# A change to a kernel

A Trainium2 kernel in Tile. Each change is traced through the code before it is run; then its result is given, and at the end why.

## The kernel

This version passes the check below. Parts that the changes do not touch are left out, as marked.

~~~python
from contextlib import ExitStack
import concourse.bass as bass
import concourse.tile as tile
from concourse import mybir
from concourse.bass import ds
from concourse.masks import make_identity
from concourse._compat import with_exitstack
F32 = mybir.dt.float32
BF16 = mybir.dt.bfloat16
I32 = mybir.dt.int32
U32 = mybir.dt.uint32
AF = mybir.ActivationFunctionType
ALU = mybir.AluOpType
AX = mybir.AxisListType
PSUM = bass.MemoryType.PSUM
DRAM = bass.MemoryType.DRAM
P = 128
LN_EPS = 1e-5
NORM_EPS = 1e-12
GRP = 4
COLS = 8
RUN = 32
SUB = 18
def n_chunks(items, bins):
    return (items + bins * (P - 1)) // P
@with_exitstack
def gps_kernel(ctx: ExitStack, tc: tile.TileContext, x, src, dst, ew, wqkvT, bqkv, wprojT, bproj,
               temp, gate_w, gate_b, wpack, b2, gamma, beta, out):
    nc = tc.nc
    N, C = x.shape
    H = temp.shape[1]
    D = C // H
    NE = gate_w.shape[1]
    ROW = wpack.shape[1]
    KC = C // P
    FF = next(f for f in range(P, 8192, P) if KC * f + (f // P) * C + f // P == ROW)
    NF = FF // P
    EP, EC = src.shape
    NT = (N + P - 1) // P
    CHM = n_chunks(2 * N, NE)
    SCALE = float(D) ** 0.25
    ND = D // 2 + 1
    NQ = ND * D
    FW = NQ + D + 1
    HH = P // D
    NF2 = H // HH
    FPC = P // D
    NJ = (ND - 1) // FPC
    MAIN = (ND - 1) * D
    TAIL = FW - MAIN
    KG0 = NF2 * TAIL
    KS0 = KG0 + NF2 * P
    HD = D // 2
    assert MAIN == 512 and NJ * FPC == ND - 1 and KS0 + NF2 <= 512
    NS = EC // COLS
    HC = COLS // 2
    LIST = SUB * P
    BROW = LIST + RUN
    NROW = 2 * NT * BROW + P * RUN
    assert EC == NS * COLS and NT <= 64 and EP < P and EP > 96 and N < 2 ** 13
    assert C == KC * P and HH * D == P and NF2 == KC and GRP * P == 512
    def rows_of(t):
        return min(P, N - t * P)
    groups = [list(range(g, min(g + GRP, NT))) for g in range(0, NT, GRP)]
    def rows_dma(eng, dram, sb, g, store):
        full = [t for t in g if rows_of(t) == P]
        if full:
            d = dram[full[0] * P:(full[-1] + 1) * P, :].rearrange("(t p) c -> p t c", p=P)
            s = sb[:, :len(full), :]
            eng.dma_start(d, s) if store else eng.dma_start(s, d)
        for t in g:
            r = rows_of(t)
            if r < P:
                d, s = dram[t * P:t * P + r, :], sb[:r, t - g[0], :]
                eng.dma_start(d, s) if store else eng.dma_start(s, d)
    const = ctx.enter_context(tc.tile_pool(name="const", bufs=1))
    dram = ctx.enter_context(tc.tile_pool(name="dram", bufs=1, space=DRAM))
    big = ctx.enter_context(tc.tile_pool(name="big", bufs=1))
    xn_d = dram.tile([N, C], F32, name="xn_d")
    xb_d = dram.tile([NT * P, C], F32, name="xb_d")
    es_d = [dram.tile([2 * NROW], F32, name=f"es{i}_d") for i in range(2)]
    ln_d = dram.tile([1 + NT * P, C], F32, name="ln_d")
    ys_d = dram.tile([1 + 2 * NT * P + P, C], F32, name="ys_d")
    WROW = ROW + C
    wp_d = dram.tile([NE * P, WROW], F32, name="wp_d")
    hold = big.tile([P, GRP * len(groups), C], F32, name="hold")
    acc = big.tile([P, NT, C], F32, name="acc")
    def early(o, dtype=F32):
        return acc.rearrange("p t c -> p (t c)")[:, o * EC:(o + 1) * EC].bitcast(dtype)
    srci, dstl, ewf, tmpi, lanf, dstf = (early(i, t) for i, t in enumerate((I32, I32, F32, I32, F32, F32)))
    nc.sync.dma_start(srci[:EP], src)
    nc.scalar.dma_start(dstl[:EP], dst)
    nc.scalar.dma_start(ewf[:EP], ew)
    ident = const.tile([P, P], F32, name="ident")
    make_identity(nc, ident)
    ones = const.tile([P, P], F32, name="ones")
    nc.vector.memset(ones, 1.0)
    before = const.tile([P, P], F32, name="before")
    nc.gpsimd.affine_select(out=before, in_=ones, pattern=[[1, P]], base=0, channel_multiplier=-1,
                            compare_op=ALU.is_gt, fill=0.0)
    iota = const.tile([P, P], F32, name="iota")
    nc.gpsimd.iota(iota, pattern=[[1, P]], base=0, channel_multiplier=0,
                   allow_small_or_imprecise_dtypes=True)
    pidx = const.tile([P, 1], F32, name="pidx")
    nc.gpsimd.iota(pidx, pattern=[[0, 1]], base=0, channel_multiplier=1,
                   allow_small_or_imprecise_dtypes=True)
    zeros = const.tile([P, 512], F32, name="zeros")
    nc.vector.memset(zeros, 0.0)
    wq = acc[:, NT - 2 * 3:, :].rearrange("p t c -> p (t c)").rearrange("p (k f) -> p k f", k=KC)
    bq = acc[:, NT - 3 * 3:NT - 2 * 3, :].rearrange("p t c -> p (t c)")
    nc.sync.dma_start(wq, wqkvT.rearrange("(k p) f -> p k f", p=P))
    wp = const.tile([P, KC, C], F32, name="wp")
    nc.sync.dma_start(wp, wprojT.rearrange("(k p) f -> p k f", p=P))
    gw = const.tile([P, KC, NE], F32, name="gw")
    nc.sync.dma_start(gw, gate_w.rearrange("(k p) f -> p k f", p=P))
    def row_bcast(v, n, name, t=None):
        if t is None:
            t = const.tile([P, n], F32, name=name)
        nc.sync.dma_start(t, bass.AP(tensor=v.tensor, offset=v.offset, ap=[[0, P], [1, n]]))
        return t
    row_bcast(bqkv, 3 * C, "bq", bq)
    bp = row_bcast(bproj, C, "bp")
    gb = row_bcast(gate_b, NE, "gb")
    gam = row_bcast(gamma, C, "gam")
    bet = row_bcast(beta, C, "bet")
    fac = const.tile([P, 2, H], F32, name="fac")
    nc.sync.dma_start(fac[:, 0], bass.AP(tensor=temp.tensor, offset=temp.offset, ap=[[0, P], [1, H]]))
    nc.vector.tensor_scalar(fac[:, 0], fac[:, 0], SCALE, None, op0=ALU.mult)
    nc.vector.memset(fac[:, 1], SCALE)
    eps = const.tile([P, 2, H], F32, name="eps")
    nc.vector.memset(eps[:, 0], NORM_EPS / SCALE)
    nc.vector.memset(eps[:, 1], NORM_EPS)
    NTE = NT + (-NT) % GRP
    ohall = const.tile([P, NTE, 2, NE], BF16, name="ohall")
    nc.gpsimd.memset(ohall, 0.0)
    rankm = const.tile([P, NT, 2], F32, name="rankm")
    nc.vector.memset(rankm, 0.0)
    top = const.tile([P, NT, 2], F32, name="top")
    nc.vector.memset(top, 0.0)
    WBUF = 4
    assert WBUF < CHM <= 512
    widx = const.tile([P, CHM], I32, name="widx")
    gidx = const.tile([P, CHM], I32, name="gidx")
    sidx = const.tile([P, CHM], I32, name="sidx")
    jidx = const.tile([P, CHM], F32, name="jidx")
    nc.gpsimd.iota(jidx, pattern=[[1, CHM]], base=0, channel_multiplier=0,
                   allow_small_or_imprecise_dtypes=True)
    entry = const.tile([P, 2 * NT], F32, name="entry")
    nc.gpsimd.iota(entry, pattern=[[1, 2 * NT]], base=1, channel_multiplier=2 * NT,
                   allow_small_or_imprecise_dtypes=True)
    spill = const.tile([P, 1], F32, name="spill")
    nc.gpsimd.iota(spill, pattern=[[0, 1]], base=1 + 2 * NT * P, channel_multiplier=1,
                   allow_small_or_imprecise_dtypes=True)
    beforeb = const.tile([P, P], BF16, name="beforeb")
    nc.vector.tensor_copy(beforeb, before)
    onesb = const.tile([P, P], BF16, name="onesb")
    nc.vector.memset(onesb, 1.0)
    ctr = const.tile([P, D + D], F32, name="ctr")
# ... lines 159 to 162 left out
    pair = const.tile([P, ND - 1, D], F32, name="pair")
    c0 = ctr[:, :]
    nc.vector.tensor_tensor(
        pair, bass.AP(tensor=c0.tensor, offset=c0.offset, ap=[c0.ap[0], [0, ND - 1], [1, D]]),
        bass.AP(tensor=c0.tensor, offset=c0.offset, ap=[c0.ap[0], [1, ND - 1], [1, D]]), op=ALU.add)
    nc.vector.tensor_copy(pair[:, 0, :], ctr[:, :D])
    pairf = pair.rearrange("p d i -> p (d i)")
    idv = ident.rearrange("p (h c) -> p h c", c=D)
    half = const.tile([P, HH, HD], F32, name="half")
    nc.vector.tensor_add(half, idv[:, :, :HD], idv[:, :, HD:])
    headof = const.tile([P, HH], F32, name="headof")
    nc.vector.tensor_reduce(headof, idv, AX.X, ALU.add)
    headof2 = const.tile([P, HH], F32, name="headof2")
    nc.vector.tensor_reduce(headof2, ident.rearrange("p (a h c) -> p h a c", h=HH, c=HD), AX.XY, ALU.add)
    blk1 = const.tile([P, HH, D], F32, name="blk1")
    nc.vector.tensor_copy(blk1, headof[:, :, None].to_broadcast([P, HH, D]))
    s4 = const.tile([P, 1], F32, name="s4")
    nc.vector.memset(s4, SCALE ** 4)
    qT = [hold[:, GRP * g:GRP * (g + 1), :].rearrange("p t c -> p (t c)")
          .rearrange("p (k n) -> p k n", k=KC) for g in range(len(groups))]
    wsq = const.tile([P, NF2, NJ, P], F32, name="wsq")
    wtl = const.tile([NF2 * HH * HD, NF2, P], F32, name="wtl")
    wlin = const.tile([P, NF2, P], F32, name="wlin")
    wden = const.tile([P, NF2, P], F32, name="wden")
    wcol = const.tile([P, 2, NF2], F32, name="wcol")
    def stats(mv, i, src_ap, r, pool):
        st = pool.tile([P, 6], F32, name="bst", bufs=3)
        nc.vector.bn_stats(st[:r], src_ap)
        nc.vector.bn_aggr(mv[:r, i, :], st[:r])
    def transposed(pool, ps_pool, src_ap, r, name, ps_name):
        ps = ps_pool.tile([P, KC, P], F32, name=ps_name)
        for k in range(KC):
            nc.tensor.transpose(ps[:, k, :r], src_ap[:, k * P:(k + 1) * P], ident[:r, :r])
        t = pool.tile([P, KC, P], F32, name=name, bufs=2)
        nc.scalar.copy(t[:, :, :r], ps[:, :, :r])
        return t
    def features(pool, ext, h0, r):
        f = pool.tile([P, HH, FW], F32, name="feat", tag="feat", bufs=2)
        e = ext[:r, h0:h0 + HH, :]
        nc.vector.tensor_tensor(
            bass.AP(tensor=f.tensor, offset=f.offset,
                    ap=[[f.ap[0][0], r], [FW, HH], [D, ND], [1, D]]),
            bass.AP(tensor=e.tensor, offset=e.offset,
                    ap=[e.ap[0], [e.ap[1][0], HH], [0, ND], [1, D]]),
            bass.AP(tensor=e.tensor, offset=e.offset,
                    ap=[e.ap[0], [e.ap[1][0], HH], [1, ND], [1, D]]),
            op=ALU.mult)
        nc.scalar.copy(f[:r, :, NQ:NQ + D], e[:, :, 0:D])
        nc.scalar.copy(f[:r, :, NQ + D:FW], ones[:r, :HH].rearrange("p (h o) -> p h o", o=1))
        return f
    nodes = ctx.enter_context(ExitStack())
    edge = nodes.enter_context(tc.tile_pool(name="edge", bufs=1))
    pgn = nodes.enter_context(tc.tile_pool(name="pgnn", bufs=1, space=PSUM))
    dsti = edge.tile([P, NT, SUB], I32, name="dsti")
    lane = edge.tile([P, NT, SUB], F32, name="lane")
    wedge = edge.tile([P, NT, SUB], F32, name="wedge")
    okf = edge.tile([P, 1], F32, name="okf")
    flag = edge.tile([1, 1], I32, name="flag")
    per = 2 * NROW // P
    assert NROW * 2 == per * P
    for e in es_d:
        v = e.rearrange("(p n) -> p n", p=P)
        for o in range(0, per, 2048):
            n = min(2048, per - o)
            z = bass.AP(tensor=zeros.tensor, offset=zeros.offset,
                        ap=[zeros.ap[0], [0, n // 512], [1, 512]]) if n % 512 == 0 else None
            if z is not None:
                nc.gpsimd.dma_start(v[:, o:o + n].rearrange("p (a b) -> p a b", b=512), z)
            else:
                for q in range(o, o + n, 512):
                    m = min(512, o + n - q)
                    nc.gpsimd.dma_start(v[:, q:q + m], zeros[:, :m])
    srt = ExitStack()
    sp = srt.enter_context(tc.tile_pool(name="sort", bufs=1))
    spp = srt.enter_context(tc.tile_pool(name="sort_p", bufs=1, space=PSUM))
    if rows_of(NT - 1) < P:
        nc.sync.dma_start(xb_d[N:NT * P, :], zeros[:NT * P - N, :C])
    nc.sync.dma_start(ln_d[0:1, :], zeros[:1, :C])
    if rows_of(NT - 1) < P:
        r0 = rows_of(NT - 1)
        nc.sync.dma_start(ln_d[1:, :].rearrange("(p t) c -> p t c", t=NT)[r0:, NT - 1, :],
                          zeros[:P - r0, :C])
    binf = sp.tile([P, EC], F32, name="binf")
    rec = sp.tile([P, EC, 2], F32, name="rec")
# ... lines 247 to 254 left out
    rank = sp.tile([P, EC], F32, name="rank")
    pick = sp.tile([P, NS + 1], BF16, name="pick")
    isrow = sp.tile([P, 1], F32, name="isrow")
    nc.vector.tensor_scalar(isrow, pidx, float(EP), None, op0=ALU.is_equal)
    nc.vector.tensor_copy(pick, isrow.to_broadcast([P, NS + 1]))
    live = sp.tile([P, 1], F32, name="live")
    base = sp.tile([P, 1], F32, name="base")
    upper = sp.tile([P, 1], F32, name="upper")
    spare = sp.tile([P, 1], F32, name="spare")
    nc.vector.tensor_scalar(upper, pidx, 64.0, None, op0=ALU.is_ge)
    nc.vector.scalar_tensor_tensor(spare, upper, -64.0, pidx, op0=ALU.mult, op1=ALU.add)
    nc.vector.tensor_scalar(live, spare, float(NT), None, op0=ALU.is_lt)
    nc.vector.scalar_tensor_tensor(base, upper, float(NT), spare, op0=ALU.mult, op1=ALU.add)
    nc.vector.tensor_scalar(base, base, float(BROW), None, op0=ALU.mult)
    nc.vector.tensor_scalar(spare, pidx, float(RUN), float(2 * NT * BROW), op0=ALU.mult, op1=ALU.add)
    nc.vector.tensor_sub(base, base, spare)
    nc.vector.tensor_mul(base, base, live)
    nc.vector.tensor_add(base, base, spare)
    nc.vector.tensor_scalar(base, base, 2.0, None, op0=ALU.mult)
    nc.vector.tensor_scalar(live, live, -2.0, None, op0=ALU.mult)
    nc.vector.scalar_tensor_tensor(base, live, -float(LIST), base, op0=ALU.mult, op1=ALU.add)
    room = sp.tile([P, 1], F32, name="room")
    nc.vector.memset(room, float(LIST))
    OHB = 5
    ohs, ohfs, crows = [], [], []
    for i in range(OHB):
        ohs.append(sp.tile([P, COLS * NT + 16], BF16, name=f"oh{i}"))
        ohfs.append(sp.tile([P, COLS * NT + 16], F32, name=f"ohf{i}"))
        crows.append(sp.tile([P, 2, 64], BF16, name=f"crow{i}"))
        nc.gpsimd.memset(ohfs[i], 0.0)
        nc.gpsimd.memset(crows[i], 0.0)
    cum = spp.tile([P, 512], F32, name="cum")
    nc.tensor.matmul(cum, ones, zeros, start=True, stop=False, skip_group_check=True)
    rks, crs, ros, runs, idxs = {}, {}, {}, {}, {}
    def hot(s):
        oh = ohs[s % OHB]
        nc.vector.tensor_tensor(
            oh[:EP, :COLS * NT].rearrange("p (c b) -> p c b", b=NT),
            iota[:EP, None, :NT].to_broadcast([EP, COLS, NT]),
            binf[:EP, s * COLS:(s + 1) * COLS, None].to_broadcast([EP, COLS, NT]), op=ALU.is_equal)
        rk = spp.tile([P, COLS, NT], F32, name="rk", bufs=2)
        ohc = oh[:EP, :COLS * NT].rearrange("p (c b) -> p c b", b=NT)
        nc.tensor.matmul(rk, beforeb[:EP, :], ohc, start=True, stop=False, skip_group_check=True)
        for h in range(2):
            c0 = h * HC
            for k in range(1, HC):
                nc.tensor.matmul(rk[:, c0 + k:c0 + HC, :], onesb[:EP, :], ohc[:, c0:c0 + HC - k, :],
                                 start=False, stop=k == HC - 1, skip_group_check=True)
        rks[s] = rk
    def cast(s):
        nc.scalar.copy(ohfs[s % OHB][:EP, :COLS * NT], ohs[s % OHB][:EP, :COLS * NT])
    def counts(s):
        crow = crows[s % OHB]
        nc.scalar.copy(crow[96:, :, :NT],
                       rks[s][96:].rearrange("p (h c) b -> p h c b", h=2)[:, :, HC - 1, :])
        for lo, h, o in ((0, 0, 1), (0, 1, 1), (64, 0, 0), (64, 1, 1)):
            nc.tensor.matmul(cum[lo:lo + 64, s + o:NS + 1], crow[96:, h, :], pick[96:, s + o:], start=False,
                             stop=False, skip_group_check=True)
    def place(s):
        rk, oh = rks.pop(s), ohs[s % OHB]
        prod = sp.tile([P, COLS, NT], F32, name="prod", bufs=2)
        nc.vector.tensor_tensor(prod[:EP], rk[:EP],
                                oh[:EP, :COLS * NT].rearrange("p (c b) -> p c b", b=NT), op=ALU.mult)
        rs = rank[:EP, s * COLS:(s + 1) * COLS]
        nc.vector.tensor_reduce(rs, prod[:EP], AX.X, ALU.add)
        ohr = sp.tile([P, COLS, RUN], F32, name="ohr", bufs=2)
        nc.vector.tensor_tensor(ohr[:EP], iota[:EP, None, :RUN].to_broadcast([EP, COLS, RUN]),
                                rs[:, :, None].to_broadcast([EP, COLS, RUN]), op=ALU.is_equal)
        cr = sp.tile([P, COLS, RUN, 2], F32, name="cr", bufs=3)
        nc.gpsimd.tensor_tensor(cr[:EP], ohr[:EP, :, :, None].to_broadcast([EP, COLS, RUN, 2]),
                                rec[:EP, s * COLS:(s + 1) * COLS, None, :]
                                .to_broadcast([EP, COLS, RUN, 2]), op=ALU.mult)
        crs[s] = cr
    def collect(s):
        cr, ohf = crs.pop(s), ohfs[s % OHB]
        ro = spp.tile([P, 2 * RUN], F32, name="ro", bufs=2)
        for c in range(HC):
            for h in range(2):
                k = h * HC + c
                nc.tensor.matmul(ro[64 * h:64 * h + 64], ohf[:EP, k * NT:k * NT + 64],
                                 cr[:EP, k].rearrange("p r f -> p (r f)"), start=c == 0, stop=c == HC - 1,
                                 skip_group_check=True)
        ros[s] = ro
    def evict(s):
        run = sp.tile([P, 2 * RUN], F32, name="run", bufs=4)
        nc.scalar.copy(run, ros.pop(s))
        idx = sp.tile([P, 1], I32, name="idx", bufs=4)
        left = sp.tile([P, 1], F32, name="left", bufs=4)
        nc.scalar.activation(left, cum[:, s:s + 1], AF.Relu, scale=-1.0, bias=room)
        nc.scalar.activation(idx, left, AF.Identity, scale=live, bias=base)
        runs[s], idxs[s] = run, idx
    def scatter(s):
        e = es_d[s % 2]
        nc.gpsimd.indirect_dma_start(
            out=e.rearrange("(n k) -> n k", k=2 * RUN),
            out_offset=bass.IndirectOffsetOnAxis(ap=idxs.pop(s), axis=1), in_=runs.pop(s), in_offset=None)
    lns = {}
    def norm_load(g):
        xg = sp.tile([P, GRP, C], F32, name="xl", bufs=3)
        rows_dma(nc.sync, x, xg, g, False)
        mv = sp.tile([P, GRP, 2], F32, name="mvl", bufs=3)
        if rows_of(g[-1]) < P:
            nc.vector.memset(mv, 1.0)
        lns[g[0]] = xg, mv
    def norm_stats(t):
        xg, mv = lns[t - t % GRP]
        stats(mv, t % GRP, xg[:rows_of(t), t % GRP, :], rows_of(t), sp)
    def norm_out(g):
# ... lines 363 to 365 left out
        std = sp.tile([P, GRP], F32, name="std", bufs=2)
# ... lines 367 to 371 left out
        nb = sp.tile([P, GRP], F32, name="nb", bufs=2)
        nc.vector.scalar_tensor_tensor(nb[:, :n], mv[:, :n, 0], -1.0, std[:, :n], op0=ALU.mult,
                                       op1=ALU.mult)
        xo = sp.tile([P, GRP, C], F32, name="xo", bufs=2)
# ... lines 376 to 382 left out
    def piece():
        while pieces:
            try:
                next(pieces[0])
                return
            except StopIteration:
                pieces.pop(0)
    with tc.manual_schedule():
# ... lines 391 to 416 left out
        bad = sp.tile([P, 2], F32, name="bad")
        nc.vector.memset(bad, 0.0)
        top1 = sp.tile([P, 1], F32, name="top1")
# ... lines 420 to 422 left out
        nbad = spp.tile([P, 2], F32, name="nbad")
# ... lines 424 to 428 left out
    gp = nodes.enter_context(tc.tile_pool(name="gnn", bufs=1))
    def unpack(b0, n):
        parts = []
        for e in es_d:
            for h in range(2):
                t = gp.tile([P, 7, SUB, 2], F32, name="part", bufs=4)
# ... lines 435 to 441 left out
        both = gp.tile([P, 7, SUB], I32, name="both", bufs=2)
# ... lines 443 to 447 left out
    CHE = NT * SUB
# ... lines 449 to 451 left out
    def fetch(j):
        b, o = divmod(j, SUB)
        m = gp.tile([P, C], F32, name="msg", bufs=10)
        nc.gpsimd.indirect_dma_start(
            out=m, out_offset=None, in_=xn_d,
            in_offset=bass.IndirectOffsetOnAxis(ap=dsti[:, b, o:o + 1], axis=0))
        s = gp.tile([P, P], F32, name="sel", bufs=10)
        nc.vector.tensor_scalar(s, iota, lane[:, b, o:o + 1], wedge[:, b, o:o + 1], op0=ALU.is_equal,
                                op1=ALU.mult)
        msgs[j] = m, s
    def seg(n, ahead=8):
        state["owed"] += n
        while state["owed"] > 0:
# ... lines 465 to 476 left out
            if o == 0:
                state["ps"] = pgn.tile([P, C], F32, name="agg")
# ... lines 479 to 485 left out
    work = sums.enter_context(tc.tile_pool(name="work1", bufs=2))
    pgs = ExitStack()
    pgm = pgs.enter_context(tc.tile_pool(name="pa", bufs=1, space=PSUM))
    gram = pgm.tile([P, NF2 + 1, 512], F32, name="gram")
# ... lines 490 to 493 left out
    def qkv_load(g):
        xa = work.tile([P, GRP, C], F32, name="xa", bufs=2)
        rows_dma(nc.sync, xn_d, xa, g, False)
        xas[g[0]] = xa
    def qkv(t):
# ... lines 499 to 502 left out
        o = pgm.tile([P, 2, 512], F32, name="qkv")
# ... lines 504 to 510 left out
    def gram_tile(t, n):
        r, gi, i = rows_of(t), t // GRP, t % GRP
        o = qkvs.pop(t)
        qk = work.tile([P, 2 * H, D], F32, name="qk")
        nc.vector.tensor_add(qk[:r].rearrange("p h d -> p (h d)"), o[:r, 0, :2 * C], bq[:r, :2 * C])
        sq = work.tile([P, 2 * H, D], F32, name="sq", bufs=1)
        nc.scalar.activation(sq[:r], qk[:r], AF.Square)
        vt = work.tile([P, C], F32, name="vt")
# ... lines 519 to 522 left out
        nrm = work.tile([P, 2 * H], F32, name="nrm")
# ... lines 524 to 529 left out
        ext = work.tile([P, H, D + D // 2], F32, name="ext")
        nc.vector.tensor_mul(ext[:r, :, :D], qk[:r, H:, :], nrm[:r, H:, None].to_broadcast([r, H, D]))
        nc.scalar.copy(ext[:r, :, D:], ext[:r, :, :D // 2])
        kn = work.tile([P, C], F32, name="kn")
        nc.scalar.copy(kn[:r].rearrange("p (h d) -> p h d", d=D), ext[:r, :, :D])
        qn = work.tile([P, H, D], F32, name="qn")
        nc.vector.tensor_mul(qn[:r], qk[:r, :H, :], nrm[:r, :H, None].to_broadcast([r, H, D]))
        last = t == NT - 1
        for hf in range(NF2):
            f = features(work, ext, hf * HH, r)
            if hf == 0:
                tp = pgm.tile([P, KC, P], F32, name="tp")
# ... lines 542 to 570 left out
    with tc.If(fv > 0):
        with tc.tile_pool(name="all", bufs=1) as ap_, tc.tile_pool(name="all_p", bufs=1, space=PSUM) as app:
            s0 = ap_.tile([P, EC], I32, name="s0")
            d0 = ap_.tile([P, EC], I32, name="d0")
            w0 = ap_.tile([P, EC], F32, name="w0")
            f0 = ap_.tile([P, EC], F32, name="f0")
# ... lines 577 to 580 left out
            fsum = ap_.tile([P, C], F32, name="fsum")
            fcol = ap_.tile([P, 2, COLS], F32, name="fcol")
            icol = ap_.tile([P, COLS], I32, name="icol")
            with tc.For_i(0, NT, 1) as fb:
                nc.sync.dma_start(fsum, xb_d[ds(fb * P, P), :])
                with tc.For_i(0, EC, COLS) as fc:
# ... lines 587 to 589 left out
                    fp_ = app.tile([P, C], F32, name="fp_")
                    for k in range(COLS):
                        fm = ap_.tile([P, C], F32, name="fm", bufs=2)
# ... lines 593 to 595 left out
                        fs = ap_.tile([P, P], F32, name="fs", bufs=2)
# ... lines 597 to 603 left out
    work = sums.enter_context(tc.tile_pool(name="workw", bufs=1))
    gsum = work.tile([P, NF2 + 1, 512], F32, name="gsum")
    nc.scalar.copy(gsum, gram)
    pgs.close()
    with tc.tile_pool(name="pw", bufs=2, space=PSUM) as pw:
        conv = work.tile([P, NJ, D], F32, name="conv", bufs=1)
        for j in range(NJ):
            ps = pw.tile([P, P], F32, name="wps")
# ... lines 612 to 614 left out
        convt = work.tile([D, D], F32, name="convt", bufs=1)
        nc.vector.tensor_add(convt, ctr[:D, :D], ctr[:D, HD:HD + D])
        nc.vector.tensor_scalar(convt, convt, -0.5, None, op0=ALU.mult)
        spread = work.tile([TAIL, 2 * P], F32, name="spread", bufs=1)
# ... lines 619 to 624 left out
        def masked(o, ps, by, f):
            n = o.shape[0]
            nc.vector.scalar_tensor_tensor(
                o.rearrange("p (h c) -> p h c", c=D), ps.rearrange("p (h c) -> p h c", c=D), f,
                by[:n, :, None].to_broadcast([n, HH, D]), op0=ALU.mult, op1=ALU.mult)
        for hf in range(NF2):
            gT = work.tile([P, NJ + 1, P], F32, name="gT", bufs=1)
            for j in range(NJ):
                ps = pw.tile([P, P], F32, name="wps")
                nc.tensor.transpose(ps, gsum[:, hf, j * P:(j + 1) * P], ident)
                nc.scalar.copy(gT[:, j, :], ps)
            ps = pw.tile([P, P], F32, name="wps")
# ... lines 637 to 639 left out
            ps = pw.tile([P, P], F32, name="wps")
# ... lines 641 to 644 left out
            ps = pw.tile([P, P], F32, name="wps")
            nc.tensor.matmul(ps, spread[:, :P], gT[:TAIL, NJ, :], start=True, stop=True)
            masked(wtl[:, hf, :], ps, headof2, 0.5 / N)
            ps = pw.tile([P, P], F32, name="wps")
# ... lines 649 to 658 left out
    work = mixs.enter_context(tc.tile_pool(name="work3", bufs=2))
    pb = mixs.enter_context(tc.tile_pool(name="pb", bufs=1, space=PSUM))
    xbs = {}
    def base_load(gi):
        if gi < len(groups):
            xg = work.tile([P, GRP, C], F32, name="xg", bufs=2)
            g = groups[gi]
            nc.sync.dma_start(xg[:, :len(g), :], xb_d[g[0] * P:(g[-1] + 1) * P, :]
                              .rearrange("(t p) c -> p t c", p=P))
            xbs[gi] = xg
    def square(ps, w):
        sq = work.tile([P, 512], F32, name="sqf", bufs=10)
        nc.scalar.activation(sq[:, :w], ps[:, :w], AF.Square)
        return sq
    def start_group(gi):
        g = groups[gi]
        w = sum(rows_of(t) for t in g)
        ps = pb.tile([P, 512], F32, name="fp", bufs=4)
        for hf in range(NF2):
            nc.tensor.matmul(ps[hf * HH * HD:(hf + 1) * HH * HD, :w], half.rearrange("p h c -> p (h c)"),
                             qT[gi][:, hf, :w], start=True, stop=True)
        return dict(gi=gi, g=g, w=w, q=qT[gi], tail=square(ps, w), qf={}, rec={}, y={},
                    oT=work.tile([P, KC, 512], F32, name="oT"))
    def sums_of(G, hf, j):
        w, out = G["w"], []
        for h in range(HH):
            ps = pb.tile([P, 512], F32, name="fp", bufs=4)
            nc.tensor.matmul(ps[:, :w], pairf[h * D:(h + 1) * D, j * P:(j + 1) * P],
                             G["q"][h * D:(h + 1) * D, hf, :w], start=True, stop=True)
            out.append(square(ps, w))
        return out
    def apply(G, hf, j, f):
        w = G["w"]
        if j == 0:
            y = G["y"][hf] = pb.tile([P, 512], F32, name="y")
            o = hf * HH * HD
            nc.tensor.matmul(y[:, :w], wlin[:, hf, :], G["q"][:, hf, :w], start=True, stop=False,
                             skip_group_check=True)
            nc.tensor.matmul(y[:, :w], wtl[o:o + HH * HD, hf, :], G["tail"][o:o + HH * HD, :w],
                             start=False, stop=False, skip_group_check=True)
        y = G["y"][hf]
        for h in range(HH):
            nc.tensor.matmul(y[h * D:(h + 1) * D, :w], wsq[:, hf, j, h * D:(h + 1) * D],
                             f[h][:, :w], start=False, stop=j == NJ - 1, skip_group_check=True)
        if j == NJ - 1:
            nc.vector.scalar_tensor_tensor(G["oT"][:, hf, :w], y[:, :w], wcol[:, 0, hf:hf + 1],
                                           G["rec"][hf][:, :w], op0=ALU.add, op1=ALU.mult)
    def forms(G, hf):
        w = G["w"]
        den = pb.tile([P, 512], F32, name="den")
        nc.tensor.matmul(den[:, :w], wden[:, hf, :], G["q"][:, hf, :w], start=True, stop=True)
        t = G["qf"][hf] = work.tile([P, 512], F32, name="qf")
        nc.vector.scalar_tensor_tensor(t[:, :w], den[:, :w], wcol[:, 1, hf:hf + 1],
                                       G["q"][:, hf, :w], op0=ALU.add, op1=ALU.mult)
    def inverse(G, hf):
        w = G["w"]
        den = pb.tile([P, 512], F32, name="den")
        nc.tensor.matmul(den[:, :w], blk1.rearrange("p h c -> p (h c)"), G["qf"][hf][:, :w], start=True,
                         stop=True)
        t = G["rec"][hf] = work.tile([P, 512], F32, name="rec")
        nc.scalar.activation(t[:, :w], den[:, :w], AF.Identity, bias=s4)
        for c in range(0, w, P):
            nc.vector.reciprocal(t[:, c:min(c + P, w)], t[:, c:min(c + P, w)])
    def project(G, i):
        t = G["g"][i]
        r, xg = rows_of(t), xbs[G["gi"]]
        pj = pb.tile([P, C], F32, name="pj", tag="den")
# ... lines 726 to 731 left out
        if i == 0:
            G["mv"] = work.tile([P, GRP, 2], F32, name="mv")
            if rows_of(G["g"][-1]) < P:
                nc.vector.memset(G["mv"], 1.0)
        nc.vector.tensor_add(hold[:r, t, :], hold[:r, t, :], acc[:r, t, :])
        stats(G["mv"], i, hold[:r, t, :], r, work)
    tots = [const.tile([P, NE], F32, name="tot0")]
    nc.vector.memset(tots[0], 0.0)
    def gate(G):
        g, n, mv = G["g"], len(G["g"]), G["mv"]
        rstd = work.tile([P, GRP], F32, name="rstd")
# ... lines 743 to 746 left out
        nb = work.tile([P, GRP], F32, name="nb")
        nc.vector.scalar_tensor_tensor(nb[:, :n], mv[:, :n, 0], -1.0, rstd[:, :n], op0=ALU.mult,
                                       op1=ALU.mult)
        i8 = work.tile([P, GRP, 8], U32, name="i8")
        def normed(i):
            r, t = rows_of(g[i]), g[i]
            nc.scalar.activation(acc[:r, t, :], hold[:r, t, :], AF.Identity, scale=rstd[:r, i:i + 1],
                                 bias=nb[:r, i:i + 1])
        yield
        normed(0)
        for i, t in enumerate(g):
            r = rows_of(t)
            yield
            tp = pb.tile([P, KC, P], F32, name="tp", tag="gt")
            for k in range(KC):
                nc.tensor.transpose(tp[:, k, :r], acc[:r, t, k * P:(k + 1) * P], ident[:r, :r])
            xT = work.tile([P, KC, P], F32, name="xT", bufs=1)
            nc.scalar.copy(xT[:, :, :r], tp[:, :, :r])
            if i + 1 < n:
                normed(i + 1)
            if i == n - 1:
                rows = ln_d[1:, :].rearrange("(p t) c -> p t c", t=NT)
                for p0, p1, a, b in [(0, P, 0, n)] if r == P else [(0, P, 0, n - 1), (0, r, n - 1, n)]:
                    if a < b:
                        nc.sync.dma_start(rows[p0:p1, g[a]:g[b - 1] + 1, :], acc[p0:p1, g[a]:g[b - 1] + 1, :])
            yield
            lg = pb.tile([P, NE], F32, name="lg", tag="gt")
            for k in range(KC):
                nc.tensor.matmul(lg[:r], xT[:, k, :r], gw[:, k, :], start=k == 0, stop=k == KC - 1)
            ls = work.tile([P, NE], F32, name="ls")
            nc.vector.tensor_add(ls[:r], lg[:r], gb[:r])
            m8 = work.tile([P, 8], F32, name="m8")
# ... lines 779 to 782 left out
        i2 = work.tile([P, GRP, 2], F32, name="i2")
        for a, b in [(0, n)] if rows_of(g[-1]) == P else [(0, n - 1), (n - 1, n)]:
            if a < b:
                r = rows_of(g[b - 1])
                nc.vector.tensor_copy(i2[:r, a:b, :], i8[:r, a:b, 0:2])
                nc.vector.tensor_tensor(
                    ohall[:r, g[a]:g[b - 1] + 1, :, :],
                    iota[:r, None, None, :NE].to_broadcast([r, b - a, 2, NE]),
                    i2[:r, a:b, :, None].to_broadcast([r, b - a, 2, NE]), op=ALU.is_equal)
        yield
        rk = pb.tile([P, 2 * GRP + 1, NE], F32, name="rk", tag="gt")
        oh = ohall.rearrange("p t k e -> p (t k) e")[:, 2 * g[0]:, :]
        m = 2 * n
        nc.tensor.matmul(rk[:, :m + 1, :], beforeb, oh[:, 0:m + 1, :], start=True, stop=False,
                         skip_group_check=True)
        for k in range(1, m + 1):
            nc.tensor.matmul(rk[:, k:m + 1, :], onesb, oh[:, 0:m + 1 - k, :], start=False, stop=k == m,
                             skip_group_check=True)
        rt = work.tile([P, 2 * GRP + 1, NE], F32, name="rt", bufs=1)
        yield
        tot = const.tile([P, NE], F32, name=f"tot{len(tots)}")
        nc.vector.tensor_tensor(rt[:, :m + 1, :], rk[:, :m + 1, :],
                                tots[-1][:, None, :].to_broadcast([P, m + 1, NE]), op=ALU.add)
        nc.vector.tensor_copy(tot, rt[:, m, :])
        tots.append(tot)
        nc.vector.tensor_tensor(rt[:, :m, :], rt[:, :m, :], oh[:, :m, :], op=ALU.mult)
        nc.vector.tensor_reduce(rankm[:, g[0]:g[-1] + 1, :].rearrange("p t k -> p (t k)"), rt[:, :m, :],
                                AX.X, ALU.add)
    gates = []
    def tick():
        while gates:
            try:
                next(gates[0])
                return True
            except StopIteration:
                gates.pop(0)
        return False
    with tc.manual_schedule():
        base_load(0)
        state["dve"] = True
        prev = last = None
        for gi in range(len(groups)):
            G = start_group(gi)
            for hf in range(NF2):
                for j in range(NJ):
# ... lines 828 to 837 left out
                    if prev and 0 <= i < len(prev["g"]):
                        project(prev, i)
                        if i == len(prev["g"]) - 1:
                            gates.append(gate(prev))
                            xbs.pop(prev["gi"])
                            base_load(gi + 1)
# ... lines 844 to 846 left out
            xg, n = xbs[gi], len(G["g"])
            nc.vector.tensor_add(xg[:, :n, :], xg[:, :n, :], bp[:, None, :].to_broadcast([P, n, C]))
            prev = G
        apply(*last)
        for i in range(len(prev["g"])):
            project(prev, i)
        gates.append(gate(prev))
        while tick():
            seg(2)
        assert state["a"] == CHE
    mixs.close()
    nodes.close()
    NTP = 2 * NT
    with tc.tile_pool(name="list", bufs=1) as lp, tc.tile_pool(name="list_p", bufs=1, space=PSUM) as lpp, \
            tc.manual_schedule():
        nci = lp.tile([P, NE], I32, name="nci")
        nc.vector.tensor_scalar(nci, tots[-1], float(P - 1), None, op0=ALU.add)
        nc.vector.tensor_scalar(nci, nci, 7, None, op0=ALU.logical_shift_right)
        nchunk = lp.tile([P, NE], F32, name="nchunk")
        nc.vector.tensor_copy(nchunk, nci)
        cend = lp.tile([P, NE], F32, name="cend")
        nc.vector.tensor_tensor_scan(cend, nchunk, zeros[:, :NE], 0.0, op0=ALU.add, op1=ALU.add)
        base = lp.tile([P, NE], F32, name="base")
        nc.vector.tensor_sub(base, cend, nchunk)
        nc.vector.tensor_scalar(base, base, float(P), 1.0, op0=ALU.mult, op1=ALU.add)
        ob = lp.tile([P, NTP, NE], F32, name="ob")
        nc.vector.tensor_tensor(ob, ohall[:, :NT].rearrange("p t k e -> p (t k) e"),
                                base[:, None, :].to_broadcast([P, NTP, NE]), op=ALU.mult)
        slot = lp.tile([P, NTP], F32, name="slot")
        nc.vector.tensor_reduce(slot, ob, AX.X, ALU.add)
        sloti = lp.tile([P, NTP], I32, name="sloti")
        nc.vector.scalar_tensor_tensor(sloti, slot, -1.0, rankm.rearrange("p t k -> p (t k)"),
                                       op0=ALU.add, op1=ALU.add)
        hl = lp.tile([P, 2, NTP], I32, name="hl")
        nc.vector.tensor_scalar(hl[:, 0], sloti, 7, None, op0=ALU.logical_shift_right)
        nc.vector.tensor_scalar(hl[:, 1], sloti, P - 1, None, op0=ALU.bitwise_and)
        hlf = lp.tile([P, 2, NTP], F32, name="hlf")
        nc.vector.tensor_copy(hlf, hl)
        pl = lpp.tile([P, CHM], F32, name="pl")
        BAT = 14
        for c0 in range(0, NTP, BAT):
            w = min(BAT, NTP - c0)
            hi1 = lp.tile([P, BAT, CHM], F32, name="hi1", bufs=2)
            nc.vector.tensor_tensor(hi1[:, :w], jidx[:, None, :].to_broadcast([P, w, CHM]),
                                    hlf[:, 0, c0:c0 + w, None].to_broadcast([P, w, CHM]), op=ALU.is_equal)
            lo1 = lp.tile([P, BAT, P], F32, name="lo1", bufs=2)
            nc.vector.tensor_tensor(lo1[:, :w], iota[:, None, :].to_broadcast([P, w, P]),
                                    hlf[:, 1, c0:c0 + w, None].to_broadcast([P, w, P]), op=ALU.is_equal)
            dve = c0 // BAT % 2 == 1
            if dve:
                nc.vector.tensor_tensor(hi1[:, :w], hi1[:, :w], entry[:, c0:c0 + w, None]
                                        .to_broadcast([P, w, CHM]), op=ALU.mult)
            for c in range(w):
                if not dve:
                    nc.scalar.mul(hi1[:, c, :], hi1[:, c, :], entry[:, c0 + c:c0 + c + 1])
                nc.tensor.matmul(pl, lo1[:, c, :], hi1[:, c, :], start=c0 + c == 0, stop=c0 + c == NTP - 1)
            if c0 == 0:
                ge = lp.tile([P, CHM, NE], F32, name="ge")
                nc.vector.tensor_tensor(ge, jidx[:, :, None].to_broadcast([P, CHM, NE]),
                                        cend[:, None, :].to_broadcast([P, CHM, NE]), op=ALU.is_ge)
                ef = lp.tile([P, CHM], F32, name="ef")
                nc.vector.tensor_reduce(ef, ge, AX.X, ALU.add)
                nc.vector.tensor_scalar(ef, ef, float(NE - 1), float(P), op0=ALU.min, op1=ALU.mult)
                nc.vector.tensor_scalar(widx, ef, pidx, None, op0=ALU.add)
                same = lp.tile([P, CHM], F32, name="same")
                nc.vector.tensor_tensor(same[:, WBUF:], ef[:, WBUF:], ef[:, :CHM - WBUF], op=ALU.is_equal)
                nc.vector.scalar_tensor_tensor(same[:, WBUF:], same[:, WBUF:], float(NE * P), ef[:, WBUF:],
                                               op0=ALU.mult, op1=ALU.add)
                nc.vector.tensor_scalar(widx[:, WBUF:], same[:, WBUF:], pidx, None, op0=ALU.add)
        nc.vector.tensor_scalar(gidx, pl, 1.0, None, op0=ALU.add)
        nc.vector.tensor_scalar(gidx, gidx, 1, None, op0=ALU.logical_shift_right)
        none = lp.tile([P, CHM], F32, name="none")
        nc.vector.tensor_scalar(none, pl, 0.0, spill, op0=ALU.is_equal, op1=ALU.mult)
        nc.vector.tensor_tensor(sidx, none, pl, op=ALU.add)
    with tc.tile_pool(name="moe", bufs=3) as mp, tc.tile_pool(name="pm", bufs=2, space=PSUM) as pm, \
            tc.manual_schedule():
        W2 = KC * FF
        B1 = W2 + NF * C
        wts = [mp.tile([P, WROW], F32, name=f"wt{b}", bufs=1) for b in range(WBUF)]
        xcs, xTs, hTs, ycs = {}, {}, {}, {}
        def weights(j):
            nc.gpsimd.indirect_dma_start(
                out=wts[j % WBUF], out_offset=None, in_=wp_d,
                in_offset=bass.IndirectOffsetOnAxis(ap=widx[:, j:j + 1], axis=0),
                bounds_check=NE * P - 1, oob_is_err=False)
        def tokens(j):
            xcs[j] = mp.tile([P, C], F32, name="xc", bufs=8)
            nc.gpsimd.indirect_dma_start(
                out=xcs[j], out_offset=None, in_=ln_d,
                in_offset=bass.IndirectOffsetOnAxis(ap=gidx[:, j:j + 1], axis=0))
        def turn(j, k):
            if k == 0:
                xTs[j] = pm.tile([P, KC, P], F32, name="tp"), mp.tile([P, KC, P], F32, name="xcT")
            ps, t = xTs[j]
            nc.tensor.transpose(ps[:, k, :], xcs[j][:, k * P:(k + 1) * P], ident)
            if k == KC - 1:
                nc.scalar.copy(t, ps)
        def hidden(j, f):
            wt, xT = wts[j % WBUF], xTs[j][1]
            if f == 0:
                hTs[j] = mp.tile([P, NF, P], F32, name="hT", bufs=2)
            ph = pm.tile([P, P], F32, name="ph", bufs=4)
            for k in range(KC):
                nc.tensor.matmul(ph, wt[:, k * FF + f * P:k * FF + (f + 1) * P], xT[:, k, :], start=k == 0,
                                 stop=k == KC - 1)
            nc.scalar.activation(hTs[j][:, f, :], ph, AF.Relu, bias=wt[:, B1 + f:B1 + f + 1])
        def result(j, f):
            wt, hT = wts[j % WBUF], hTs[j]
            if f == 0:
                ycs[j] = pm.tile([P, C], F32, name="py"), mp.tile([P, C], F32, name="yc", bufs=4)
                nc.vector.tensor_add(xcs[j], xcs[j], wt[:, ROW:])
            py, yc = ycs[j]
            nc.tensor.matmul(py, hT[:, f, :], wt[:, W2 + f * C:W2 + (f + 1) * C], start=f == 0,
                             stop=f == NF - 1)
            if f == NF - 1:
                nc.vector.tensor_add(yc, py, xcs.pop(j))
                xTs.pop(j), hTs.pop(j)
        def back(j):
            nc.gpsimd.indirect_dma_start(
                out=ys_d, out_offset=bass.IndirectOffsetOnAxis(ap=sidx[:, j:j + 1], axis=0),
                in_=ycs.pop(j)[1], in_offset=None)
        for j in range(4):
            tokens(j)
            if j < WBUF - 1:
                weights(j)
        for k in range(KC):
            turn(0, k)
        nc.vector.tensor_sub(top[:, :, 1], top[:, :, 1], top[:, :, 0])
        nc.scalar.activation(top[:, :, 1], top[:, :, 1], AF.Exp)
        nc.vector.tensor_scalar(top[:, :, 0], top[:, :, 1], 1.0, None, op0=ALU.add)
        nc.vector.reciprocal(top[:, :, 0], top[:, :, 0])
        nc.vector.tensor_mul(top[:, :, 1], top[:, :, 1], top[:, :, 0])
        for j in range(CHM + 1):
            for f in range(NF):
                if j < CHM:
                    hidden(j, f)
                if j + 1 < CHM and f < KC:
                    turn(j + 1, f)
                lag, part = divmod(f + NF // 2, NF)
                if 0 <= j - 1 + lag < CHM:
                    result(j - 1 + lag, part)
                if f == 0 and j + 4 < CHM:
                    tokens(j + 4)
                if f == NF // 2 - 1:
                    if j + WBUF - 1 < CHM:
                        weights(j + WBUF - 1)
                    if j:
                        back(j - 1)
# ... lines 995 to 997 left out
    with tc.tile_pool(name="fin", bufs=2) as fp, tc.manual_schedule():
        ys = ys_d[1:1 + 2 * NT * P, :].rearrange("(p t k) c -> p t k c", t=NT, k=2)
        loads, outs = {}, {}
        def load(gi):
            g = groups[gi]
            y = loads[gi] = fp.tile([P, GRP, 2, C], F32, name="y2", bufs=4)
            for i, t in enumerate(g):
                if rows_of(t) < P:
                    nc.sync.dma_start(y[:rows_of(t), i], ys[:rows_of(t), t])
            full = [t for t in g if rows_of(t) == P]
            if full:
                nc.sync.dma_start(y[:, :len(full)], ys[:, full[0]:full[-1] + 1])
        def scaled(gi):
            y = loads[gi]
            for i, t in enumerate(groups[gi]):
                r = rows_of(t)
                nc.scalar.mul(y[:r, i, 0, :], y[:r, i, 0, :], top[:r, t, 0:1])
        def combine(gi):
            g, y = groups[gi], loads.pop(gi)
            n = len(g)
            z = fp.tile([P, GRP, C], F32, name="z", bufs=6)
            mv = fp.tile([P, GRP, 2], F32, name="mv", bufs=3)
# ... lines 1020 to 1028 left out
            rstd = fp.tile([P, GRP], F32, name="rstd", bufs=3)
# ... lines 1030 to 1032 left out
        def normed(gi):
            g, (z, mv, rstd) = groups[gi], outs[gi]
            n = len(g)
            nc.vector.reciprocal(rstd[:, :n], rstd[:, :n])
            nb = fp.tile([P, GRP], F32, name="nb", bufs=3)
            nc.vector.scalar_tensor_tensor(nb[:, :n], mv[:, :n, 0], -1.0, rstd[:, :n], op0=ALU.mult,
                                           op1=ALU.mult)
            for i, t in enumerate(g):
                r = rows_of(t)
                nc.scalar.activation(z[:r, i, :], z[:r, i, :], AF.Identity, scale=rstd[:r, i:i + 1],
                                     bias=nb[:r, i:i + 1])
                nc.gpsimd.tensor_tensor(z[:r, i, :], z[:r, i, :], gam[:r], op=ALU.mult)
        def finish(gi):
            g, z = groups[gi], outs.pop(gi)[0]
            n, r = len(g), rows_of(g[-1])
            for a, b, r in [(0, n, P)] if r == P else [(0, n - 1, P), (n - 1, n, r)]:
                if a < b:
                    nc.vector.tensor_add(z[:r, a:b, :], z[:r, a:b, :], hold[:r, g[a]:g[b - 1] + 1, :])
            rows_dma(nc.sync, out, z, g, True)
# ... lines 1052 to 1065 left out
def _edge_shape(n):
    p = next(p for p in range(P, 0, -1) if n % p == 0)
    return p, n // p
def kernel(x, src, dst, edge_weight, L0_mix_Wqkv, L0_mix_bqkv, L0_mix_Wproj, L0_mix_bproj,
# ... lines 1070 to 1081 left out
    wpack = np.concatenate([
        a["w1"].reshape(e, c // P, P, f).transpose(0, 2, 1, 3).reshape(e * P, -1),
        a["w2"].reshape(e, f // P, P, c).transpose(0, 2, 1, 3).reshape(e * P, -1),
        a["b1"].reshape(e, f // P, P).transpose(0, 2, 1).reshape(e * P, -1)], axis=1)
    ins = [
        ("x", a["x"]), ("src", a["src"].reshape(es)), ("dst", a["dst"].reshape(es)),
# ... lines 1088 to 1090 left out
        ("gamma", a["gamma"][None]), ("beta", a["beta"][None])]
    nc = bacc.Bacc("TRN2", target_bir_lowering=False, num_devices=1)
    arrays, args = {}, []
    for name, v in ins:
        v = np.ascontiguousarray(v)
        arrays[f"in_{name}"] = v
        args.append(nc.dram_tensor(f"in_{name}", v.shape, mybir.dt.from_np(v.dtype),
                                   kind="ExternalInput").ap())
    args.append(nc.dram_tensor("out_0", a["x"].shape, F32, kind="ExternalOutput").ap())
    with tile.TileContext(nc) as tc:
# ... lines 1101 to 1104 left out
~~~

## The check

Each version is built for the chip and then run in the instruction-level simulator with its race detector on. The run must end, and the outputs must be finite and agree with the reference within bounds. A version can fail by a data race, a semaphore race, a deadlock, NaN or inf, wrong values, a read of memory that it has not written, or a refusal by the build. The simulator fills memory that was never written with NaN and refuses most reads of bytes that still belong to an earlier tile. Tile gives a tile its slot at its first write; tiles of one tag take their slots in the order in which the code first writes them, while other ready work may be reordered; a deadlock over slots is found when the kernel is built.

## Change 1, to the kernel above

~~~diff
--- before.py
+++ after.py
@@ -137,13 +137,17 @@
     nc.vector.memset(rankm, 0.0)
     top = const.tile([P, NT, 2], F32, name="top")
     nc.vector.memset(top, 0.0)
-    WBUF = 4
+    WBUF = 6
+    CHL = (CHM + WBUF - 1) // WBUF
     assert WBUF < CHM <= 512
     widx = const.tile([P, CHM], I32, name="widx")
     gidx = const.tile([P, CHM], I32, name="gidx")
     sidx = const.tile([P, CHM], I32, name="sidx")
-    jidx = const.tile([P, CHM], F32, name="jidx")
-    nc.gpsimd.iota(jidx, pattern=[[1, CHM]], base=0, channel_multiplier=0,
+    jidx = const.tile([P, CHL * WBUF], F32, name="jidx")
+    nc.gpsimd.iota(jidx, pattern=[[1, CHL * WBUF]], base=0, channel_multiplier=0,
+                   allow_small_or_imprecise_dtypes=True)
+    jlane = const.tile([P, CHL, WBUF], F32, name="jlane")
+    nc.gpsimd.iota(jlane, pattern=[[1, CHL], [0, WBUF]], base=0, channel_multiplier=0,
                    allow_small_or_imprecise_dtypes=True)
     entry = const.tile([P, 2 * NT], F32, name="entry")
     nc.gpsimd.iota(entry, pattern=[[1, 2 * NT]], base=1, channel_multiplier=2 * NT,
@@ -857,6 +861,15 @@
     mixs.close()
     nodes.close()
     NTP = 2 * NT
+    wtp = ctx.enter_context(tc.tile_pool(name="wts", bufs=1))
+    wts = [acc.rearrange("p t c -> p (t c)")[:, b * WROW:(b + 1) * WROW] for b in range(WBUF - 1)]
+    wts.append(wtp.tile([P, WROW], F32, name="wt"))
+    assert (WBUF - 1) * WROW <= NT * C
+    def weights(j):
+        nc.gpsimd.indirect_dma_start(
+            out=wts[j % WBUF], out_offset=None, in_=wp_d,
+            in_offset=bass.IndirectOffsetOnAxis(ap=widx[:, j:j + 1], axis=0),
+            bounds_check=NE * P - 1, oob_is_err=False)
     with tc.tile_pool(name="list", bufs=1) as lp, tc.tile_pool(name="list_p", bufs=1, space=PSUM) as lpp, \
             tc.manual_schedule():
         nci = lp.tile([P, NE], I32, name="nci")
@@ -882,12 +895,24 @@
         nc.vector.tensor_scalar(hl[:, 1], sloti, P - 1, None, op0=ALU.bitwise_and)
         hlf = lp.tile([P, 2, NTP], F32, name="hlf")
         nc.vector.tensor_copy(hlf, hl)
+        held = lp.tile([P, CHL * WBUF], F32, name="held")
+        nc.vector.tensor_scalar(held, jidx, cend[:, NE - 1:NE], None, op0=ALU.is_lt)
+        lanes = lp.tile([P, 3, WBUF], F32, name="lanes")
+        nc.vector.tensor_reduce(lanes[:, 0], held.rearrange("p (i l) -> p l i", l=WBUF), AX.X, ALU.add)
+        nc.vector.tensor_tensor_scan(lanes[:, 1], lanes[:, 0], zeros[:, :WBUF], 0.0, op0=ALU.add, op1=ALU.add)
+        nc.vector.tensor_sub(lanes[:, 2], lanes[:, 1], lanes[:, 0])
+        cidx = lp.tile([P, CHL, WBUF], F32, name="cidx")
+        nc.vector.tensor_tensor(cidx, jlane, lanes[:, 2][:, None, :].to_broadcast([P, CHL, WBUF]), op=ALU.add)
+        cidx = cidx.rearrange("p i l -> p (i l)")
+        full = lp.tile([P, CHL * WBUF], F32, name="full")
+        nc.vector.scalar_tensor_tensor(full, cidx, 1.0, held, op0=ALU.add, op1=ALU.mult)
+        nc.vector.tensor_scalar(full, full, -1.0, None, op0=ALU.add)
         pl = lpp.tile([P, CHM], F32, name="pl")
         BAT = 14
         for c0 in range(0, NTP, BAT):
             w = min(BAT, NTP - c0)
             hi1 = lp.tile([P, BAT, CHM], F32, name="hi1", bufs=2)
-            nc.vector.tensor_tensor(hi1[:, :w], jidx[:, None, :].to_broadcast([P, w, CHM]),
+            nc.vector.tensor_tensor(hi1[:, :w], full[:, None, :CHM].to_broadcast([P, w, CHM]),
                                     hlf[:, 0, c0:c0 + w, None].to_broadcast([P, w, CHM]), op=ALU.is_equal)
             lo1 = lp.tile([P, BAT, P], F32, name="lo1", bufs=2)
             nc.vector.tensor_tensor(lo1[:, :w], iota[:, None, :].to_broadcast([P, w, P]),
@@ -902,7 +927,7 @@
                 nc.tensor.matmul(pl, lo1[:, c, :], hi1[:, c, :], start=c0 + c == 0, stop=c0 + c == NTP - 1)
             if c0 == 0:
                 ge = lp.tile([P, CHM, NE], F32, name="ge")
-                nc.vector.tensor_tensor(ge, jidx[:, :, None].to_broadcast([P, CHM, NE]),
+                nc.vector.tensor_tensor(ge, cidx[:, :CHM, None].to_broadcast([P, CHM, NE]),
                                         cend[:, None, :].to_broadcast([P, CHM, NE]), op=ALU.is_ge)
                 ef = lp.tile([P, CHM], F32, name="ef")
                 nc.vector.tensor_reduce(ef, ge, AX.X, ALU.add)
@@ -913,6 +938,8 @@
                 nc.vector.scalar_tensor_tensor(same[:, WBUF:], same[:, WBUF:], float(NE * P), ef[:, WBUF:],
                                                op0=ALU.mult, op1=ALU.add)
                 nc.vector.tensor_scalar(widx[:, WBUF:], same[:, WBUF:], pidx, None, op0=ALU.add)
+                for j in range(WBUF - 1):
+                    weights(j)
         nc.vector.tensor_scalar(gidx, pl, 1.0, None, op0=ALU.add)
         nc.vector.tensor_scalar(gidx, gidx, 1, None, op0=ALU.logical_shift_right)
         none = lp.tile([P, CHM], F32, name="none")
@@ -922,13 +949,7 @@
             tc.manual_schedule():
         W2 = KC * FF
         B1 = W2 + NF * C
-        wts = [mp.tile([P, WROW], F32, name=f"wt{b}", bufs=1) for b in range(WBUF)]
         xcs, xTs, hTs, ycs = {}, {}, {}, {}
-        def weights(j):
-            nc.gpsimd.indirect_dma_start(
-                out=wts[j % WBUF], out_offset=None, in_=wp_d,
-                in_offset=bass.IndirectOffsetOnAxis(ap=widx[:, j:j + 1], axis=0),
-                bounds_check=NE * P - 1, oob_is_err=False)
         def tokens(j):
             xcs[j] = mp.tile([P, C], F32, name="xc", bufs=8)
             nc.gpsimd.indirect_dma_start(
@@ -967,8 +988,6 @@
                 in_=ycs.pop(j)[1], in_offset=None)
         for j in range(4):
             tokens(j)
-            if j < WBUF - 1:
-                weights(j)
         for k in range(KC):
             turn(0, k)
         nc.vector.tensor_sub(top[:, :, 1], top[:, :, 1], top[:, :, 0])
~~~

### Trace

1. Hunks in order.
   - Constants: `WBUF` goes from 4 to 6, `CHL` is new, `jidx` widens to `CHL * WBUF`, and `jlane` [P, CHL, WBUF] is new in `const`.
   - Before the list block: pool `wts` opens. Five weight buffers become slices of `acc` and one is the tile `wt`. `weights` moves here.
   - List block: `held`, `lanes`, `cidx` and `full` are new. `hi1` compares against `full`, and `ge` against `cidx`.
   - After `widx`: five calls `weights(j)`.
   - Moe block: the four old tiles, the old `weights` and its prologue calls go.

2. What sizes do the printed asserts fix? `MAIN == 512` means (D/2)·D = 512, so D = 32, HH = 4, ND = 17 and TAIL = 65. `KS0 + NF2 <= 512` gives 194·NF2 <= 512, so KC = NF2 is at most 2. The view `wq` holds 6·C elements as KC rows of 3C, so KC = 2 and C = 256. The slice `ohf[:EP, k * NT:k * NT + 64]` with k = 7 must fit 8·NT + 16, so NT >= 48; the other assert gives NT <= 64. ROW is 4·FF + FF/128. FF is not printed as a number. With FF = 512, ROW = 2052 and WROW = 2308.

3. Does `assert (WBUF - 1) * WROW <= NT * C` hold? 5·2308 = 11540, and 48·256 = 12288, so it holds for every allowed NT at FF = 512. At FF = 1024 five buffers need 21800, above 16384, and the build would stop. The old moe block at FF = 1024 would take 4·17440 = 69760 bytes beside `hold` and `acc` of at least 49152 each, plus about 23 KiB of moe tiles and the constants. The assert is thus open only through the unseen FF.

4. Is the lane map one to one? Position j = 6i + l. Take a total of 100 chunks and CHM = 103, so CHL = 18. `held` is 1 for j < 100. Lanes 0 to 3 count 17 and lanes 4 and 5 count 16. The inclusive scan gives 17, 34, 51, 68, 84, 100, and `lanes[:, 2]` gives 0, 17, 34, 51, 68, 84. First trip, j = 0..5: chunks 0, 17, 34, 51, 68, 84. Middle, j = 50 (i = 8, l = 2): chunk 42. Last held, j = 99 (i = 16, l = 3): chunk 67, the end of lane 3. Each chunk appears once, at a position below the total and hence below CHM.

5. What of unheld positions? j = 100 is i = 16, l = 4: `cidx` = 84, the first chunk of lane 5. `full` becomes (84+1)·0 − 1 = −1, which no chunk number equals, so `pl` is 0. Then `gidx` is 0, the zero row of `ln_d`, and `sidx` is `spill`. No entry is written twice.

6. Are the new operands legal? `cend[:, NE - 1:NE]` is a [P, 1] fp32 scalar. The reduction of `"p (i l) -> p l i"` runs along the free dimension, which the Trainium skill allows on VectorE. The scan reads `lanes[:, 0]` and `zeros[:, :WBUF]` and writes `lanes[:, 1]`, a different region. The broadcast of `lanes[:, 2]` matches [P, CHL, WBUF]. All lie in SBUF and start at partition 0, so the quadrant rule is not touched. Every operand is written before its read; `jlane` is written by its iota in full.

7. Does the expert index follow the new order? `ge` counts the ends at or below `cidx`, the chunk number at each position, so `ef` is that chunk's expert times P. At j >= 6, `same` compares `ef` with position j − 6, the same lane and the same buffer j % 6. Equal experts add NE·P, above `bounds_check`, and the load is skipped with that expert still in the buffer. Positions 0 to 5 are never biased, so all six buffers are loaded whole before any skip.

8. Is `widx` written before the early loads? `for j in range(WBUF - 1): weights(j)` follows the last `widx` write in the `c0 == 0` branch. It reads columns 0 to 4, written by the full-width `tensor_scalar`. Tile orders that write before the DMA.

9. Can a load overwrite `acc` while it is wanted? `acc` holds normalised rows, read by transposes and by `nc.sync.dma_start(rows[p0:p1, ...], acc[...])` into `ln_d`. These are issued before `while tick()` ends, ahead of the loads. The slices are views of the tile `acc`, so the write-after-read dependency is seen and the load waits for the store's completion. The issue on different queues would not order them, as the Trainium skill says of DMAs; the semaphore does.

10. Does a later line read old `acc`? `tokens` takes rows from `ln_d`, `result` adds `xcs[j]`, and `finish` adds `hold`. Printed lines of `combine` use `y`, `z` and `mv`; its middle is partly left out, as are `kernel`, `gate`, `project` and others. No printed line reads `acc` after the overwrite except as weights.

11. Is the refill distance right? At trip j and f = NF//2 − 1, `weights(j + 5)` writes buffer (j + 5) % 6 = (j − 1) % 6. With NF = 4, trip j runs `result(j - 1, 2)` at f = 0 and `result(j - 1, 3)` at f = 1, before the refill in code. First: j = 0 loads buffer 5, the `wt` tile, first used at chunk position 5. Middle: j = 50 loads position 55 into buffer 1, last used by position 49. Last: j = 97 loads position 102; j = 98 skips. No two live positions share a buffer.

12. Do lifetimes and names hold? `wtp` is entered after `mixs.close()` and `nodes.close()`, so pool nesting stays ordered, and it stays open through moe. `full` in `rows_dma` and `load` is local to each. `W2` and `B1` slices work on the views with the same column counts. The moe block loses four buffers and one remains. The `fin` pool gains 9232 bytes beside it; the SBUF total with `hold` and `acc` cannot be formed without N. No wait is hand-written, and each data dependency points to an earlier instruction, so the waits for data form no cycle.

13. Forecast. No fault follows from the printed lines. The riskiest new access is the indirect load into `acc` slices while rows are being stored to `ln_d`; the views of one tracked tile, with the stores written earlier, close it. What stays open is the unseen FF behind the assert and the hidden middle of `combine`. The expected result is a pass.

Verdict before the run: it passes the check (chance of passing: 87 in 100).

### Result

The version passed the check. It also gave the right result on a Trainium2 chip.

## Why change 1 passed

A near version read memory that it had not written, or went out of bounds:

~~~text
RuntimeError: Attempt to read data for sbuf tensor wt4_18662 (id: 3958) accessed memory that's potentially conflicting with
  - lo1_18593 (line 908, id: 3950)
~~~

From that version to this one:

~~~diff
--- before.py
+++ after.py
@@ -862,4 +862,13 @@
     nodes.close()
     NTP = 2 * NT
+    wtp = ctx.enter_context(tc.tile_pool(name="wts", bufs=1))
+    wts = [acc.rearrange("p t c -> p (t c)")[:, b * WROW:(b + 1) * WROW] for b in range(WBUF - 1)]
+    wts.append(wtp.tile([P, WROW], F32, name="wt"))
+    assert (WBUF - 1) * WROW <= NT * C
+    def weights(j):
+        nc.gpsimd.indirect_dma_start(
+            out=wts[j % WBUF], out_offset=None, in_=wp_d,
+            in_offset=bass.IndirectOffsetOnAxis(ap=widx[:, j:j + 1], axis=0),
+            bounds_check=NE * P - 1, oob_is_err=False)
     with tc.tile_pool(name="list", bufs=1) as lp, tc.tile_pool(name="list_p", bufs=1, space=PSUM) as lpp, \
             tc.manual_schedule():
@@ -930,4 +939,6 @@
                                                op0=ALU.mult, op1=ALU.add)
                 nc.vector.tensor_scalar(widx[:, WBUF:], same[:, WBUF:], pidx, None, op0=ALU.add)
+                for j in range(WBUF - 1):
+                    weights(j)
         nc.vector.tensor_scalar(gidx, pl, 1.0, None, op0=ALU.add)
         nc.vector.tensor_scalar(gidx, gidx, 1, None, op0=ALU.logical_shift_right)
@@ -939,11 +950,5 @@
         W2 = KC * FF
         B1 = W2 + NF * C
-        wts = [mp.tile([P, WROW], F32, name=f"wt{b}", bufs=1) for b in range(WBUF)]
         xcs, xTs, hTs, ycs = {}, {}, {}, {}
-        def weights(j):
-            nc.gpsimd.indirect_dma_start(
-                out=wts[j % WBUF], out_offset=None, in_=wp_d,
-                in_offset=bass.IndirectOffsetOnAxis(ap=widx[:, j:j + 1], axis=0),
-                bounds_check=NE * P - 1, oob_is_err=False)
         def tokens(j):
             xcs[j] = mp.tile([P, C], F32, name="xc", bufs=8)
@@ -984,6 +989,4 @@
         for j in range(4):
             tokens(j)
-            if j < WBUF - 1:
-                weights(j)
         for k in range(KC):
             turn(0, k)
~~~

The easiest place to break was the first fill of the weight buffers. With `WBUF = 6`, `hidden` and `result` read the weight buffers of positions 0 to 4, and the main loop loads none of these positions: its first refill is `weights(j + WBUF - 1)` at j = 0, which is position 5. Positions 0 to 4 must be loaded beforehand, and `for j in range(WBUF - 1):` around `weights(j)` does that.

The near version kept `if j < WBUF - 1:` inside `for j in range(4):`. The outer range lets only positions 0 to 3 through, so `weights(4)` is never called. Buffer 4 is first filled by `weights(10)` at j = 5, after `hidden(4, f)` has read it. Its tile, `wt4`, lay on bytes of the closed `list` pool, and the message names that read against `lo1`. With the original `WBUF = 4` the same loop sufficed: positions 0 to 2 before, 3 from trip 0.

The deciding rule, from the code, is that every buffer's load precedes its first use. The message shows the refused read. Five buffers are now views of `acc`, whose earlier store to `ln_d` is written before the loads; the passing run shows that reuse to be sound here.

The trace in hindsight. The forecast was right. Steps 8 and 11 decided it: "It reads columns 0 to 4" and "j = 0 loads buffer 5" together fill all six buffers before use. Step 7 relied on those calls for its claim that all six are loaded. The trace did not notice that the old prologue's `range(4)` would have missed position 4. FF = 512 and NF = 4 were assumed, not printed. The accepted build settles the `assert` on `acc` left open in step 3: with NT at most 64, FF = 768 would need 16670 elements against 16384, so FF is at most 640. The pass also settles the hidden middle of `combine` for this test.

To carry over. When the number of rotating buffers grows, list which call loads each buffer before its first use, and check the literal range of the prologue loop as well as the condition inside it.
